# A change to a kernel

A Trainium2 kernel in raw Bass. Each change is traced through the code before it is run; then its result is given, and at the end why.

## The inputs

From the reference program:

~~~python
kernel_name = 'mk_seq_postln_d2_jaxref_r8_4fcd9f'
~~~

The reference program's inputs, by name, type and shape:

~~~text
L0_attn_x: float32 [4, 512, 128]
L0_attn_W_qkv: float32 [384, 128]
L0_attn_W_out: float32 [128, 128]
L0_ffn_shared_w1: float32 [512, 128]
L0_ffn_shared_w2: float32 [128, 512]
L0_ffn_experts_w1: float32 [8, 512, 128]
L0_ffn_experts_w2: float32 [8, 128, 512]
L0_ffn_gate_w: float32 [8, 128]
L1_attn_norm_w: float32 [128]
L1_attn_W_in: float32 [128, 512]
L1_attn_conv_w: float32 [256, 1, 4]
L1_attn_W_x: float32 [256, 96]
L1_attn_W_dt: float32 [64, 256]
L1_attn_b_dt: float32 [256]
L1_attn_A_log: float32 [256, 16]
L1_attn_D_param: float32 [256]
L1_attn_W_out: float32 [256, 128]
L1_ffn_w_router: float32 [128, 8]
L1_ffn_w_gate: float32 [8, 128, 512]
L1_ffn_w_up: float32 [8, 128, 512]
L1_ffn_w_down: float32 [8, 512, 128]
L1_ffn_ws_gate: float32 [128, 512]
L1_ffn_ws_up: float32 [128, 512]
L1_ffn_ws_down: float32 [512, 128]
~~~

## The kernel

This version passes the check below. Parts that the changes do not touch are left out, as marked.

~~~python
import numpy as np
import concourse.bass as bass
from concourse import mybir
from contextlib import ExitStack, contextmanager
F32 = mybir.dt.float32
BF16 = mybir.dt.bfloat16
I32 = mybir.dt.int32
U32 = mybir.dt.uint32
ALU = mybir.AluOpType
ACT = mybir.ActivationFunctionType
AXX = mybir.AxisListType.X
ds = bass.ds
P = 128
D = 128
NB = 4
S = 512
QT = S // P
T = NB * S
NT = T // P
NE = 8
HID = 512
HB = HID // P
ROUTED = (2 * T + NE * (P - 1)) // P
# ... lines 24 to 27 left out
EH = EI // P
# ... lines 29 to 35 left out
NEVER = -3.0e38
class Steps:
    def __init__(self, eng, sem):
        self.eng, self.sem, self.n, self.marks = eng, sem, 0, 0
# ... lines 40 to 43 left out
    def link(self, ins):
        self.mark(ins)
        self.eng.wait_ge(self.sem, self.n)
    @contextmanager
    def loop(self, lo, hi, per):
        base, before = self.n, self.marks
# ... lines 50 to 56 left out
        self.sem, self.base = sem, base
    def at(self, n):
        return self.sem, n + self.base
def build(nc, a, out):
    ctx = ExitStack()
    with ctx:
        def sb(name, shape, dt=F32):
            return ctx.enter_context(nc.sbuf_tensor(name, shape, dt))
        def sem(name):
            return ctx.enter_context(nc.semaphore(name))
# ... lines 67 to 72 left out
        before = sb("before", [P, P])
# ... lines 74 to 76 left out
        w1 = sb("w1", [P, (NE + 1) * HID])
        w2 = sb("w2", [P, (NE + 1) * HID])
        wg = sb("wg", [P, (NE + 1) * HID])
        wu = sb("wu", [P, (NE + 1) * HID])
        wd = sb("wd", [P, (NE + 1) * HID])
# ... lines 82 to 95 left out
        nT_all = sb("nT_all", [P, T])
# ... lines 97 to 104 left out
        logits = sb("logits", [P, NT, NE])
        rank8 = sb("rank8", [P, NE]); rank8i = sb("rank8i", [P, NE], I32)
        slot_row = sb("slot_row", [P, ROUTED]); slot_rowi = sb("slot_rowi", [P, ROUTED], I32)
        eq = sb("eq", [P, NT, NE]); sc = sb("sc", [P, NT, NE]); l2 = sb("l2", [P, NT, NE])
# ... lines 109 to 119 stand in the diff
        lane = sb("lane", [P, PAIRS], BF16); slot_of = sb("slot_of", [P, PAIRS], BF16)
        counti = sb("counti", [P, P], I32); count_up = sb("count_up", [P, P], BF16)
# ... lines 122 to 131 left out
        th, ga, hs, hT = ([wide[:, (2 * j + k) * HID:(2 * j + k + 1) * HID] for k in range(2)] for j in range(4))
        yout = [sb(f"yout{k}", [P, D]) for k in range(4)]
        work = sb("work", [P, 12 * 1024])
# ... lines 135 to 151 left out
        sT = [area(6720 + 2048 * k, HB, S) for k in range(2)]
        base = [wide[:, 0:T], area(0, T)]
# ... lines 154 to 162 left out
        dA = [area(8200 + 1024 * k, EH, S) for k in range(2)]
# ... lines 164 to 174 left out
        ps = ctx.enter_context(nc.psum_tensor("ps", [P, 8, 512], F32))
        def bank(k, n=512):
            return ps[:, k, 0:n]
# ... lines 178 to 184 left out
        def x_seq(b):
            return x_all[:, ds(b * QT * D, QT * D)].rearrange("p (q w) -> p q w", w=D)
        def tiles(ap):
            return ap.rearrange("p (q d) -> p q d", d=D)
# ... lines 189 to 204 left out
        normed_set = layers("normed_set", NB); kept = layers("kept", NB)
# ... lines 206 to 208 left out
        mask_set = layers("mask_set", 1); count_ps = layers("count_ps", 1)
        counts_taken = layers("counts_taken", 1)
# ... lines 211 to 213 left out
        sh_ps = layers("sh_ps", NB * HB); gate_set = layers("gate_set", 0); sT_set = layers("sT_set", NB * HB)
        sy_ps = layers("sy_ps", NB); base_set = layers("base_set", NB)
# ... lines 216 to 219 left out
        hs_set = layers("hs_set", ROUTED); hT_ps = layers("hT_ps", ROUTED)
        hT_set = layers("hT_set", ROUTED); y_ps = layers("y_ps", ROUTED)
# ... lines 222 to 231 left out
        a_set = sem("a_set"); xn_set = sem("xn_set")
# ... lines 233 to 252 left out
        before_ps, tiles_ps = (ps[:, 0, P + k * NT * NE:P + (k + 1) * NT * NE] for k in range(2))
# ... lines 254 to 261 left out
        def _(sp):
# ... lines 263 to 300 left out
            def spread_rows(b):
# ... lines 302 to 306 left out
                for j in range(NS):
# ... lines 308 to 312 left out
                    sp.dma_start(bc_all[j % 4], bc_rows[n:n + 1, :].to_broadcast([P, 2 * S])).then_inc(bc_loaded[j % 4], 16)
# ... lines 314 to 316 left out
            with sp.Fori(0, NB) as b:
                sp.wait_ge(*layer_out[1].at(b + 1))
                sp.dma_start(out[ds(b * S, S), :].rearrange("(q p) d -> p q d", p=P),
                             x_seq(b)).then_inc(out_stored, 16)
            sp.wait_ge(out_stored, 16 * NB)
        @block.tensor
        def _(pe):
            mm_ = nc.tensor.matmul
            tr = nc.tensor.transpose
            pe.wait_ge(ld_att, 64)
            mm_(bank(5, P), wq[:, :], wk[:, :], start=True, stop=True).then_inc(w_ps, 1)
            mm_(bank(6, P), wv[:, :], woT[:, :], start=True, stop=True).then_inc(w_ps, 1)
            pe.wait_ge(consts, 4)
            pe.wait_ge(w_set, 2)
            def project(b):
                pe.wait_ge(xb_loaded, b * 16 + 16)
                for q in range(QT):
                    last = tr(ps[:, 6, q * P:(q + 1) * P], xb[:, q, :], ident[:, :])
                last.then_inc(xbT_ps, 1)
                pe.wait_ge(xbT_set, b + 1)
                mm_(bank(5), wqk[:, :], xbT, start=True, stop=True).then_inc(qm_ps, 1)
# ... lines 338 to 354 stand in the diff
                    mm_(bank(q), qmT[:, q * P:(q + 1) * P], xbT, start=True, stop=True).then_inc(scores_ps, 1)
                pe.wait_ge(v_set, b + 1)
                if not final:
# ... lines 358 to 382 left out
            pe.wait_ge(ld_gate, 32)
# ... lines 384 to 444 stand in the diff
                        expert.clear()
                        return pe.value_load(slot_e[0:1, i:i + 1], min_val=0, max_val=NE * HID)
# ... lines 447 to 449 left out
                def step(m, k):
                    i = m * RING + k
                    x, h, t, y = i + 2, i + 1, i, i - 1
                    if valid(x):
# ... lines 454 to 456 left out
                        tr(bank(0, P), xin[q][:, 0:D], ident[:, :]).then_inc(x_ps[l].sem, 1)
                    if valid(h):
# ... lines 459 to 461 left out
                        wait_pos(pe, hs_set[l], h - 1)
# ... lines 463 to 468 left out
                    if valid(t):
                        p = k % 2
                        pe.wait_ge(*hs_set[l].at(t + 1))
                        wait_pos(pe, hT_set[l], t - 1)
# ... lines 473 to 475 left out
                    if valid(y):
                        p = (k - 1) % 2
                        e = expert_of(y, k - 1)
                        pe.wait_ge(*hT_set[l].at(y + 1))
# ... lines 480 to 487 left out
            pe.wait_ge(diag_set, 2 + EH)
# ... lines 489 to 495 stand in the diff
                    pe.wait_ge(delta_set, x)
                for q in range(QT):
                    last = tr(ps[:, LOOSE[0], q * P:(q + 1) * P], xn[:, q, :], ident[:, :])
                last.then_inc(xn_ps, 1)
            def convolve(x, h):
                pe.wait_ge(xnT_set, x + 1)
# ... lines 502 to 507 stand in the diff
                    last = mm_(bank(LOOSE[h]), w_conv[:, k, h * P:(h + 1) * P], xnT[:, k:k + S], start=(k == 0), stop=(k == KC - 1))
# ... lines 509 to 514 left out
            def project_low(x):
# ... lines 516 to 519 left out
                if x >= 2:
                    pe.wait_ge(*nT_set[1].at(x - 1))
# ... lines 522 to 524 left out
            def project_dt(x):
                pe.wait_ge(dts_set, x + 1)
                if x >= 2:
                    pe.wait_ge(*logits_set[1].at(x - 1))
# ... lines 529 to 602 left out
            for k in (2, 1):
# ... lines 604 to 613 stand in the diff
            steps = Steps(act, act_step)
            def cp(dst, src, **kw):
                return A(dst, src, ACT.Copy, **kw)
            act.wait_ge(w_ps, 1)
            cp(wqk[:, :], bank(5, P)).then_inc(w_set, 1)
            act.wait_ge(w_ps, 2)
            cp(wvo[:, :], bank(6, P)).then_inc(w_set, 1)
            def project(b):
                act.wait_ge(xbT_ps, b + 1)
                cp(xbT, bank(6)).then_inc(xbT_set, 1)
            def values(b):
                act.wait_ge(v_ps, b + 1)
                cp(v_all[:, ds(b * S, S)], bank(6)).then_inc(v_set, 1)
            def router(l, b, k=5):
                act.wait_ge(*nT_ps[l].at(b + 1))
                cp(nT_all[:, b * S:(b + 1) * S], bank(k)).then_inc(nT_set[l].sem, 1)
            def attend(b, first, final):
# ... lines 631 to 641 left out
                for q in range(QT):
                    act.wait_ge(pT_ps, b * QT + (q + 1))
                    cp(pT[q % 2], bank(7)).then_inc(pT_set, 1)
# ... lines 645 to 649 left out
            act.dma_start(w1[:], a["w1"]).then_inc(ld_f0, 16)
            for b in range(1, NB - 1):
# ... lines 652 to 670 stand in the diff
                    A(egap[:, :], gap[:, :], ACT.Exp).then_inc(egap_set[l].sem, 1)
                    if l:
                        act.wait_ge(*gap_set[l].at(2))
                        A(sc[:, :, :], l2[:, :, :], ACT.Exp).then_inc(egap_set[l].sem, 1)
                def step(m, k):
                    i = m * RING + k
                    h, t, y = i + 1, i, i - 1
                    if valid(h):
                        p = (k + 1) % 2
                        act.wait_ge(*h_ps[l].at(h + 1))
                        if l:
                            wait_pos(act, hs_set[l], h - 1)
                            A(th[p], bank(4 + p), ACT.Silu).then_inc(th_set[l].sem, 1)
                        else:
                            wait_pos(act, hT_ps[l], h - 1)
                            A(hs[p], bank(4 + p), ACT.Silu).then_inc(hs_set[l].sem, 1)
                    if valid(t):
# ... lines 688 to 690 left out
                        cp(hT[p], bank(2 + p)).then_inc(hT_set[l].sem, 1)
                    if valid(y):
                        q = (k - 1) % 4
# ... lines 694 to 702 stand in the diff
                for t in range(b * QT, b * QT + QT):
                    last = A(x_tile(t), tile_of(base[1], t), ACT.Identity, bias=pull[:, t:t + 1], scale=inv2[:, 0, t:t + 1])
# ... lines 705 to 707 left out
            A(a_neg[:, :], a_log[:, :], ACT.Exp).then_inc(a_set, 1)
            act.wait_ge(taps_ps, 1)
            cp(w_dt[DTR:DTR + 1, :], ps[DTR:DTR + 1, LOOSE[1], 0:EI]).then_inc(bias_set, 1)
# ... lines 711 to 723 left out
            def take_xnT(x):
                act.wait_ge(xn_ps, x + 1)
                A(xnT[:, KC - 1:KC - 1 + S], bank(LOOSE[0]), ACT.Copy, scale=norm_w[:, 0:1]).then_inc(xnT_set, 1)
# ... lines 727 to 803 left out
            act.preload_act_table(ACT.Exp)
            soft_parts(0)
            soft_log(0)
# ... lines 807 to 816 stand in the diff
        def _(dve):
# ... lines 818 to 823 left out
            def take_logits(l, b, k=6):
                dve.wait_ge(*logit_ps[l].at(b + 1))
                V.tensor_copy(logits[:].rearrange("p t e -> p (t e)")[:, ds(b * QT * NE, QT * NE)],
                              ps[:, k, 0:QT * NE]).then_inc(logits_set[l].sem, 1)
# ... lines 828 to 836 left out
            def norm_apply(l, b):
                dve.wait_ge(*rstd_set[l].at(b + 1))
                for q in range(QT):
                    last = V.tensor_scalar(normed[:, q, :], pre[:, q, :], mv[:, q, 0:1], rstd[:, q:q + 1],
                                           ALU.subtract, ALU.mult)
                last.then_inc(normed_set[l].sem, 1)
# ... lines 843 to 849 stand in the diff
                                                  scalar=rinv[:, q:q + 1], in1=x_tile(b * QT + q),
                                                  op0=ALU.mult, op1=ALU.add)
# ... lines 852 to 857 stand in the diff
                for q in range(QT):
                    dve.wait_ge(scores_ps, b * QT + (q + 1))
                    link(V.reduce_max(mx[:, q:q + 1], bank(q), AXX))
                    V.tensor_scalar(nmx[:, q:q + 1], mx[:, q:q + 1], -SCALE, None, ALU.mult).then_inc(nmax_set, 1)
                if not final:
# ... lines 863 to 870 stand in the diff
            link(V.tensor_copy(rank8[:, :], rank8i[:, :]))
            link(V.tensor_copy(slot_row[:, :], slot_rowi[:, :]))
            link(V.memset(carry[:, :, :], 1.0))
# ... lines 874 to 879 left out
            attend(0, True, False)
# ... lines 881 to 894 stand in the diff
                    return ap.unsqueeze(2).to_broadcast(tok_exp)
                def over_t(ap):
# ... lines 897 to 967 stand in the diff
                    link(V.tensor_tensor(held[:, :], held[:, :], vacant[:, :], ALU.add))
                    link(V.tensor_scalar(held_i[:, :], held[:, :], -1.0, 0.0, ALU.add, ALU.max))
                    link(V.tensor_scalar(source[:, :], held_i[:, :], T - 1, None, ALU.bitwise_and))
# ... lines 971 to 977 stand in the diff
                        link(V.reduce_sum(zsum[:, :], sc[:, :, :], AXX))
                        link(V.tensor_scalar(zsum[:, :], zsum[:, :], 1e-8, 1.0, ALU.mult, ALU.add))
                        link(V.tensor_tensor(den[:, :], zsum[:, :], egap[:, :], ALU.add))
                    else:
# ... lines 982 to 989 stand in the diff
                    if valid(x):
# ... lines 991 to 994 left out
                    if l and valid(h):
                        p = (k + 1) % 2
# ... lines 997 to 1041 stand in the diff
                for k in range(2):
                    for q in range(QT):
                        t = b * QT + q
                        steps.mark(V.scalar_tensor_tensor(out=own[q], in0=tile_of(y_k[k], t), scalar=gates[k][:, t:t + 1],
                                                          in1=own[q], op0=ALU.mult, op1=ALU.add))
# ... lines 1047 to 1052 left out
            def variances(l, g):
# ... lines 1054 to 1057 left out
                V.tensor_scalar(spread[:, 0, first * QT:end * QT], v, LN_EPS, None, ALU.add).then_inc(var_set[l].sem, 1)
            def pull_mean(l, g):
                first, end = GROUPS[l][g]
                own = slice(first * QT, end * QT)
# ... lines 1062 to 1064 left out
            def norm_group(l, g):
                first, end = GROUPS[l][g]
                own = slice(first * QT, end * QT)
                if g == 0:
                    pull_mean(l, g)
                else:
                    dve.wait_ge(*std_set[l].at(g + 1))
                    link(V.tensor_tensor(std_inv[:, own], spread[:, 0, own], inv2[:, 0, own], ALU.mult))
                    V.tensor_tensor(rms[:, own], std_inv[:, own], inv2[:, 1, own], ALU.mult).then_inc(rms_set, 1)
                for b in range(first, end):
                    for t in range(b * QT, b * QT + QT):
                        last = V.tensor_scalar(x_tile(t), tile_of(base[l], t), all_mv[:, t, 0:1], inv2[:, 0, t:t + 1],
                                               ALU.subtract, ALU.mult)
                    last.then_inc(layer_out[l].sem, 1)
            moe(0)
# ... lines 1080 to 1087 stand in the diff
                            w_in[:, 0:EI].unsqueeze(1).to_broadcast([P, KC, EI]), ALU.mult).then_inc(taps_set, 1)
            def hand_over(x):
# ... lines 1090 to 1097 left out
                V.scalar_tensor_tensor(out=delta, in0=ps[:, LOOSE[0]:LOOSE[1] + 1:LOOSE[1] - LOOSE[0], :], scalar=0.0, in1=u2,
                                       op0=ALU.max, op1=ALU.add).then_inc(delta_set, 1)
# ... lines 1100 to 1102 left out
            def gate_sum(b):
                dve.wait_ge(y_sum, b * NS + NS)
                dve.wait_ge(zs_set, b * EH + EH)
                V.tensor_tensor(yg, ps[:, 6:8, :], zs[b % 2], ALU.mult).then_inc(yg_set, 1)
            def add_residual(b):
                dve.wait_ge(o_ps, b + 1)
                if b > 0:
                    dve.wait_ge(*normed_set[1].at(b))
                V.scalar_tensor_tensor(out=pre[:, :, :], in0=x_seq(b), scalar=2.0,
                                       in1=tiles(bank(LOOSE[1])), op0=ALU.mult, op1=ALU.add).then_inc(o_added, 1)
                dve.wait_ge(o_added, b + 1)
                norm_stats(lambda ins: ins.then_inc(stats_set[1].sem, 1))
            def state(n, j, between):
# ... lines 1116 to 1125 left out
                V.tensor_tensor_scan(st[j % 2].rearrange("p h t -> p (h t)"),
                                     dA[j % 2].rearrange("p h t -> p (h t)"),
                                     dbu.rearrange("p h t -> p (h t)"), 0.0,
                                     ALU.mult, ALU.add).then_inc(st_set, 1)
            def states(b):
                after, before = b > 0, b < NB - 1
                for j in range(NS):
                    def between():
                        if after and j == 1:
                            gate_sum(b - 1)
                        if after and j == 4:
                            add_residual(b - 1)
                        if after and j == 10:
                            take_logits(1, b - 1, LOOSE[1])
                    state(b * NS + j, j, between)
                if before:
                    hand_over(b + 1)
                    weigh_input(b + 1)
# ... lines 1144 to 1149 stand in the diff
            norm_group(0, 1)
            hand_over(0)
            weigh_input(0)
            for b in range(NB):
# ... lines 1154 to 1160 stand in the diff
        def _(pool):
            G = nc.gpsimd
# ... lines 1163 to 1167 left out
            G.memset(ones[:, :], 1.0).then_inc(consts, 1)
# ... lines 1169 to 1173 left out
            G.memset(eps[:, 1, :], RMS_EPS).then_inc(consts, 1)
            pool.wait_ge(consts, 4)
            G.memset(dts[DTR:DTR + 1, :], 1.0).then_inc(consts, 1)
            pool.wait_ge(consts, 5)
            G.iota(rank8i[:, :], pattern=[[-1, NE]], base=NE, channel_multiplier=0).then_inc(consts, 1)
            G.iota(counti[:, :], pattern=[[1, P]], base=0, channel_multiplier=0).then_inc(consts, 1)
            G.iota(group_i[:, :], pattern=[[1, PAIRS]], base=0, channel_multiplier=0).then_inc(consts, 1)
            G.iota(row_i[:, :], pattern=[[1, 1]], base=1, channel_multiplier=1).then_inc(consts, 1)
            G.iota(slot_rowi[:, :], pattern=[[P, ROUTED]], base=0, channel_multiplier=0).then_inc(consts, 1)
            def diagonals():
                pool.wait_ge(ld_ss, 16 * 10)
                pool.wait_ge(*kept[0].at(NB))
                pool.wait_ge(*nT_set[0].at(NB))
# ... lines 1187 to 1190 left out
                G.tensor_tensor(bias_diag.rearrange("p (h e) -> p h e", h=EH),
                                ident[:, :].unsqueeze(1).to_broadcast([P, EH, P]),
                                b_dt[:, :].unsqueeze(2).to_broadcast([P, EH, P]), ALU.mult).then_inc(diag_set, 1)
# ... lines 1194 to 1196 left out
            def inverse_std(l, b):
# ... lines 1198 to 1202 left out
                else:
                    link(pw)
                    link(G.tensor_tensor(shift[:, :], mv[:, :, 0], rstd[:, :], ALU.mult))
                    G.tensor_scalar(shift[:, :], shift[:, :], -1.0, None, ALU.mult).then_inc(rstd_set[l].sem, 1)
            def inverse_group(l, g):
                first, end = GROUPS[l][g]
                own = slice(first * QT, end * QT)
# ... lines 1210 to 1215 stand in the diff
                    pool.wait_ge(*normed_set[0].at(b + 1))
                    G.tensor_copy(x_seq(b), normed[:, :, :]).then_inc(kept[0].sem, 1)
# ... lines 1218 to 1220 left out
            def lost_part(x):
# ... lines 1222 to 1224 left out
                G.tensor_tensor(u2, u2, u1, ALU.add).then_inc(soft_fix, 1)
            def states(b):
                for j in range(NS):
# ... lines 1228 to 1232 left out
                    G.tensor_tensor(hc[j % 4], st[j % 2],
                                    bc_all[j % 4][:, S:2 * S].unsqueeze(1).to_broadcast([P, EH, S]), ALU.mult).then_inc(hc_set, 1)
# ... lines 1235 to 1242 left out
                    states(b)
                inverse_std(1, NB - 1)
# ... lines 1245 to 1250 stand in the diff
                    if i < ROUTED:
                        if i >= RING:
# ... lines 1253 to 1261 left out
                                             oob_is_err=False).then_inc(ys_sent[l][y % 4].sem, 16)
            norm_attention()
# ... lines 1264 to 1269 stand in the diff
    import concourse.bacc as bacc
    from concourse.bass_utils import run_bass_kernel_spmd
# ... lines 1272 to 1306 left out
~~~

## The check

Each version is built for the chip and then run in the instruction-level simulator with its race detector on. The run must end, and the outputs must be finite and agree with the reference within bounds. A version can fail by a data race, a semaphore race, a deadlock, NaN or inf, wrong values, a read of memory that it has not written, or a refusal by the build. The simulator fills memory that was never written with NaN and refuses most reads of bytes that still belong to an earlier tile.

## Change 1, to the kernel above

~~~diff
--- before.py
+++ after.py
@@ -109,11 +109,11 @@
         oh = [sb(f"oh{k}", [P, NT, NE]) for k in range(2)]
         mm = [sb(f"mm{k}", [P, NT]) for k in range(2)]
         ms = [sb(f"ms{k}", [P, NT]) for k in range(2)]
-        mask = sb("mask", [P, NT, NE])
+        mask = sb("mask", [P, NE, NT])
         gap = sb("gap", [P, NT]); egap = sb("egap", [P, NT]); den = sb("den", [P, NT]); zsum = sb("zsum", [P, NT])
         gates = [sb(f"gates{k}", [P, NT]) for k in range(2)]
         carry = sb("carry", [P, NE, NT])
-        tot = sb("tot", [P, NE, NT]); incl = sb("incl", [P, NE, NT])
+        incl = sb("incl", [P, NE, NT])
         cnt_i = sb("cnt_i", [P, NE], I32); cnt = sb("cnt", [P, NE]); ends = sb("ends", [P, NE]); offs = sb("offs", [P, NE])
         pos = sb("pos", [P, NT, NE]); posk = sb("posk", [P, NT, NE]); posf = sb("posf", [P, 2, NT])
         posi = sb("posi", [P, PAIRS], I32); lane_i = sb("lane_i", [P, PAIRS], I32); slot_i = sb("slot_i", [P, PAIRS], I32)
@@ -338,17 +338,45 @@
                 for q in range(QT):
                     last = mm_(ps[:, 6, q * P:(q + 1) * P], xbT[:, q * P:(q + 1) * P], wvo[:, :], start=True, stop=True)
                 last.then_inc(v_ps, 1)
-            def router(l, b):
+            def turn_rows(l, b):
                 pe.wait_ge(*normed_set[l].at(b + 1))
                 for q in range(QT):
                     last = tr(ps[:, 5, q * P:(q + 1) * P], normed[:, q, :], ident[:, :])
                 last.then_inc(nT_ps[l].sem, 1)
+            def score_rows(l, b):
                 pe.wait_ge(*nT_set[l].at(b + 1))
                 for q in range(QT):
                     last = mm_(ps[:, 6, q * NE:(q + 1) * NE], nT_all[:, b * S + q * P:b * S + (q + 1) * P], gate[l][:, :],
                                start=True, stop=True)
                 last.then_inc(logit_ps[l].sem, 1)
                 pe.wait_ge(*logits_set[l].at(b + 1))
+            def router(l, b):
+                turn_rows(l, b)
+                score_rows(l, b)
+            def shared_up(l, b, blocks=range(HB)):
+                pe.wait_ge(*nT_set[l].at(b + 1))
+                for j in blocks:
+                    n = b * HB + j
+                    own = slice(NE * HID + j * P, NE * HID + (j + 1) * P)
+                    if l == 0:
+                        if b > 1:
+                            pe.wait_ge(*sT_set[0].at(n - HB + 1))
+                        mm_(bank(4 + j if b else j), w1[:, own], nT_all[:, b * S:(b + 1) * S], start=True, stop=True).then_inc(sh_ps[0].sem, 1)
+                    else:
+                        if n >= 2:
+                            pe.wait_ge(*gate_set[1].at(n - 1))
+                        mm_(bank(4 + j % 2), wg[:, own], nT_all[:, b * S:(b + 1) * S], start=True, stop=True)
+                        mm_(bank(6 + j % 2), wu[:, own], nT_all[:, b * S:(b + 1) * S], start=True, stop=True)\
+                            .then_inc(sh_ps[1].sem, 1)
+            def shared_down(l, b):
+                pe.wait_ge(*sT_set[l].at((b + 1) * HB))
+                if b >= 2:
+                    pe.wait_ge(*base_set[l].at(b - 1))
+                for q in range(QT):
+                    for j in range(HB):
+                        last = mm_(ps[:, 2 + b % 2, q * P:(q + 1) * P], sT[b % 2][:, j, q * P:(q + 1) * P],
+                                   (wd if l else w2)[:, NE * HID + j * D:NE * HID + (j + 1) * D], start=(j == 0), stop=(j == HB - 1))
+                last.then_inc(sy_ps[l].sem, 1)
             def attend(b, first, final):
                 pe.wait_ge(qmT_set, b + 1)
                 for q in range(QT):
@@ -384,61 +412,51 @@
             for b in range(1, NB - 1):
                 attend(b, False, False)
             attend(NB - 1, False, True)
-            router(0, NB - 1)
-            def shared_up(l, b, blocks=range(HB)):
-                pe.wait_ge(*nT_set[l].at(b + 1))
-                for j in blocks:
-                    n = b * HB + j
-                    own = slice(NE * HID + j * P, NE * HID + (j + 1) * P)
-                    if l == 0:
-                        if b > 0:
-                            pe.wait_ge(*sT_set[0].at(n - HB + 1))
-                        mm_(bank(4 + j), w1[:, own], nT_all[:, b * S:(b + 1) * S], start=True, stop=True).then_inc(sh_ps[0].sem, 1)
-                    else:
-                        if n >= 2:
-                            pe.wait_ge(*sT_set[1].at(n - 1))
-                        mm_(bank(4 + j % 2), wg[:, own], nT_all[:, b * S:(b + 1) * S], start=True, stop=True)
-                        mm_(bank(6 + j % 2), wu[:, own], nT_all[:, b * S:(b + 1) * S], start=True, stop=True)\
-                            .then_inc(sh_ps[1].sem, 1)
+            pe.wait_ge(ld_f0, 32)
+            shared_up(0, 0, (0, 1, 2))
+            turn_rows(0, NB - 1)
+            shared_up(0, 0, (3,))
+            score_rows(0, NB - 1)
             def moe(l):
                 wa, wb, wc = ((w1, None, w2), (wg, wu, wd))[l]
                 hbank = (4, 6)
                 pe.wait_ge(*((ld_f0, 32), (ld_f1, 48))[l])
                 def counts():
                     pe.wait_ge(*mask_set[l].at(1))
-                    flat = mask[:, :, :].rearrange("p t e -> p (t e)")
+                    if l == 0:
+                        pe.wait_ge(*sT_set[0].at(HB))
+                    flat = mask[:, :, :].rearrange("p e t -> p (e t)")
                     mm_(before_ps, before[:, :], flat, start=True, stop=True)
                     mm_(tiles_ps, ones[:, :], flat, start=True, stop=True).then_inc(count_ps[l].sem, 1)
-                    pe.wait_ge(*counts_taken[l].at(1))
                 def table():
                     pe.wait_ge(*onehot_set[l].at(1))
                     for g in range(PAIRS):
                         last = mm_(ps[:, 1, 0:2 * ROUTED], lane_oh[:, g, :], marks[:, g, :, :].rearrange("p c s -> p (c s)"),
                                    start=(g == 0), stop=(g == PAIRS - 1))
                     last.then_inc(table_ps[l].sem, 1)
-                def shared_down(b):
-                    pe.wait_ge(*sT_set[l].at((b + 1) * HB))
-                    if b >= 2:
-                        pe.wait_ge(*base_set[l].at(b - 1))
-                    for q in range(QT):
-                        for j in range(HB):
-                            last = mm_(ps[:, 2 + b % 2, q * P:(q + 1) * P], sT[b % 2][:, j, q * P:(q + 1) * P],
-                                       wc[:, NE * HID + j * D:NE * HID + (j + 1) * D], start=(j == 0), stop=(j == HB - 1))
-                    last.then_inc(sy_ps[l].sem, 1)
                 if l == 0:
-                    shared_up(0, 0)
-                shared_up(l, 1, (0, 1))
+                    shared_up(l, 1, (0, 1, 2))
+                else:
+                    shared_up(l, 0, (3,))
                 counts()
-                shared_up(l, 1, (2, 3))
-                shared_down(0)
-                shared_up(l, 2)
-                shared_down(1)
-                shared_up(l, 3)
-                table()
-                shared_down(2)
-                shared_down(3)
+                shared_up(l, 1, (3,) if l == 0 else range(HB))
+                shared_down(l, 0)
+                if l == 0:
+                    shared_up(l, 2)
+                    shared_down(l, 1)
+                    table()
+                    shared_up(l, 3)
+                else:
+                    shared_up(l, 2, (0, 1))
+                    table()
+                    shared_down(l, 1)
                 pe.wait_ge(*expert_set[l].at(1))
-                pe.wait_ge(*base_set[l].at(NB))
+                pe.wait_ge(*counts_taken[l].at(1))
+                pe.wait_ge(*base_set[l].at(2))
+                if l:
+                    pe.wait_ge(*gate_set[1].at(2 * HB + 2))
+                else:
+                    pe.wait_ge(*sT_set[0].at(NB * HB))
                 expert = {}
                 def expert_of(i, k):
                     if isinstance(i, int):
@@ -489,7 +507,10 @@
             for k in range(2):
                 mm_(bank(6 + k), ones[:, :], tap_diag[:, k * 512:(k + 1) * 512], start=True, stop=True)
             mm_(ps[0:DTR + 1, LOOSE[1], 0:EI], ones[:, 0:DTR + 1], bias_diag, start=True, stop=True).then_inc(taps_ps, 1)
-            pe.wait_ge(a_set, 2)
+            pe.wait_ge(*hT_set[0].at(ROUTED))
+            shared_down(0, 2)
+            pe.wait_ge(bias_set, 1)
+            shared_down(0, 3)
             def turn_xn(x):
                 pe.wait_ge(xn_set, x + 1)
                 if x > 0:
@@ -502,6 +523,8 @@
                 if x == 0 and h == 0:
                     pe.wait_ge(taps_set, 1)
                     pe.wait_ge(bias_set, 1)
+                if x == 0 and h == 1:
+                    pe.wait_ge(*base_set[0].at(NB))
                 if h == 1 and x >= 2:
                     pe.wait_ge(o_added, x - 1)
                 for k in range(KC):
@@ -604,10 +627,14 @@
                 add_up(NB * NS - k, NS - k)
             project_out(NB - 1)
             pe.wait_ge(ld_f1, 48)
-            shared_up(1, 0)
+            shared_up(1, 0, (0, 1, 2))
             turn_normed(NB - 1)
             route_out(NB - 1)
             moe(1)
+            shared_up(1, 2, (2, 3))
+            shared_down(1, 2)
+            shared_up(1, 3)
+            shared_down(1, 3)
         @block.scalar
         def _(act):
             A = nc.scalar.activation
@@ -652,19 +679,23 @@
                 attend(b, False, False)
             act.dma_start(w2[:], a["w2"]).then_inc(ld_f0, 16)
             attend(NB - 1, False, True)
-            router(0, NB - 1)
-            def shared_silu(l, b):
-                for j in range(HB):
+            def shared_silu(l, b, blocks=range(HB)):
+                for j in blocks:
                     n = b * HB + j
                     act.wait_ge(*sh_ps[l].at(n + 1))
                     if l == 0:
                         if b >= 2:
                             act.wait_ge(*sy_ps[0].at(b - 1))
-                        A(sT[b % 2][:, j, :], bank(4 + j), ACT.Silu).then_inc(sT_set[0].sem, 1)
+                        A(sT[b % 2][:, j, :], bank(4 + j if b else j), ACT.Silu).then_inc(sT_set[0].sem, 1)
                     else:
                         if n >= 2:
                             act.wait_ge(*sT_set[1].at(n - 1))
-                        A(th[j % 2], bank(4 + j % 2), ACT.Silu).then_inc(gate_set[1].sem, 1)
+                        A(th[j % 2], bank(4 + j % 2), ACT.Silu)
+                        cp(ga[j % 2], bank(6 + j % 2)).then_inc(gate_set[1].sem, 1)
+            act.preload_act_table(ACT.Silu)
+            shared_silu(0, 0, (0, 1, 2))
+            router(0, NB - 1)
+            shared_silu(0, 0, (3,))
             def moe(l):
                 def exp_gaps():
                     act.wait_ge(*gap_set[l].at(1))
@@ -694,9 +725,13 @@
                         act.wait_ge(*y_ps[l].at(y + 1))
                         wait_pos(act, ys_sent[l][q], (m * (RING // 4) + (k - 1) // 4) * 16)
                         cp(yout[q][:, :], bank(1, D)).then_inc(yout_set[l].sem, 1)
-                for b in range(l, NB):
-                    shared_silu(l, b)
+                shared_silu(l, 1)
+                shared_silu(l, 2, (0, 1) if l else range(HB))
                 exp_gaps()
+                if l:
+                    act.wait_ge(*sT_set[1].at(2 * HB + 2))
+                else:
+                    shared_silu(l, 3)
                 slot_steps(act.Fori(0, LOOP_TRIPS), step)
             def last_norm(b):
                 act.wait_ge(pull_set, b + 2)
@@ -807,10 +842,14 @@
             for b in range(NB):
                 states(b)
             act.preload_act_table(ACT.Silu)
-            shared_silu(1, 0)
+            shared_silu(1, 0, (0, 1))
             apply_norm(NB - 1)
             router(1, NB - 1, LOOSE[0])
+            shared_silu(1, 0, (2, 3))
             moe(1)
+            act.wait_ge(*hs_set[1].at(ROUTED))
+            shared_silu(1, 2, (2, 3))
+            shared_silu(1, 3)
             for b in range(NB):
                 last_norm(b)
         @block.vector
@@ -843,7 +882,7 @@
             def reuse(l, b):
                 dve.wait_ge(*xs_stored[l].at(b * 16 + 16))
                 dve.wait_ge(*kept[l].at(b + 1))
-            def attend_norm(b):
+            def attend_norm(b, between=lambda: None):
                 dve.wait_ge(ctx_ps, b * QT + QT)
                 for q in range(QT):
                     last = V.scalar_tensor_tensor(out=pre[:, q, :], in0=ps[:, 4, q * P:(q + 1) * P],
@@ -852,6 +891,7 @@
                 last.then_inc(ctx_added, 1)
                 dve.wait_ge(ctx_added, b + 1)
                 norm_stats(lambda ins: ins.then_inc(stats_set[0].sem, 1))
+                between()
                 norm_apply(0, b)
             ATT_NORM = NORM_STEPS
             def attend(b, first, final):
@@ -863,8 +903,9 @@
                     take_qm(b + 1)
                 if not first:
                     attend_norm(b - 1)
-                    take_logits(0, b - 1)
-                    reuse(0, b - 1)
+                    if not final:
+                        take_logits(0, b - 1)
+                        reuse(0, b - 1)
                 dve.wait_ge(probs_set, b * QT + QT)
                 link(V.reciprocal(rinv, rs))
             dve.wait_ge(consts, 10)
@@ -881,14 +922,33 @@
             for b in range(1, NB - 1):
                 attend(b, False, False)
             attend(NB - 1, False, True)
-            attend_norm(NB - 1)
+            def last_but_one():
+                take_logits(0, NB - 2)
+                reuse(0, NB - 2)
+            EARLY = NT - QT
+            def top_two(t0, t1, done=link):
+                n = t1 - t0
+                own = slice(t0, t1)
+                def over_e(ap):
+                    return ap.unsqueeze(2).to_broadcast([P, n, NE])
+                src = logits
+                for k in range(2):
+                    link(V.reduce_max(mm[k][:, own], src[:, own, :], AXX))
+                    link(V.tensor_tensor(eq[:, own, :], src[:, own, :], over_e(mm[k][:, own]), ALU.is_equal))
+                    link(V.tensor_tensor(sc[:, own, :], eq[:, own, :], rank8[:, :].unsqueeze(1).to_broadcast([P, n, NE]), ALU.mult))
+                    link(V.reduce_max(ms[k][:, own], sc[:, own, :], AXX))
+                    link(V.tensor_tensor(oh[k][:, own, :], sc[:, own, :], over_e(ms[k][:, own]), ALU.is_equal))
+                    if k == 0:
+                        link(V.scalar_tensor_tensor(out=l2[:, own, :].rearrange("p t e -> p (t e)"),
+                                                    in0=oh[0][:, own, :].rearrange("p t e -> p (t e)"), scalar=NEVER,
+                                                    in1=logits[:, own, :].rearrange("p t e -> p (t e)"),
+                                                    op0=ALU.mult, op1=ALU.add))
+                        src = l2
+                done(V.tensor_tensor(mask.rearrange("p e t -> p t e")[:, own, :], oh[0][:, own, :], oh[1][:, own, :], ALU.add))
+            attend_norm(NB - 1, last_but_one)
+            dve.wait_ge(*logits_set[0].at(NB - 1))
+            top_two(0, EARLY)
             take_logits(0, NB - 1)
-            def shared_mult(b, *blocks):
-                for j in blocks:
-                    dve.wait_ge(*gate_set[1].at(b * HB + j + 1))
-                    if b >= 2:
-                        dve.wait_ge(*sy_ps[1].at(b - 1))
-                    V.tensor_tensor(sT[b % 2][:, j, :], th[j % 2], bank(6 + j % 2), ALU.mult).then_inc(sT_set[1].sem, 1)
             def moe(l):
                 tok_exp = [P, NT, NE]
                 def over_e(ap):
@@ -897,71 +957,46 @@
                     return ap.unsqueeze(1).to_broadcast(tok_exp)
                 def routing():
                     dve.wait_ge(*logits_set[l].at(NB))
-                    src = logits
-                    for k in range(2):
-                        link(V.reduce_max(mm[k][:, :], src[:, :, :], AXX))
-                        link(V.tensor_tensor(eq[:, :, :], src[:, :, :], over_e(mm[k][:, :]), ALU.is_equal))
-                        link(V.tensor_tensor(sc[:, :, :], eq[:, :, :], over_t(rank8[:, :]), ALU.mult))
-                        link(V.reduce_max(ms[k][:, :], sc[:, :, :], AXX))
-                        link(V.tensor_tensor(oh[k][:, :, :], sc[:, :, :], over_e(ms[k][:, :]), ALU.is_equal))
-                        if k == 0:
-                            link(V.scalar_tensor_tensor(out=l2[:, :, :].rearrange("p t e -> p (t e)"),
-                                                        in0=oh[0][:, :, :].rearrange("p t e -> p (t e)"), scalar=NEVER,
-                                                        in1=logits[:, :, :].rearrange("p t e -> p (t e)"),
-                                                        op0=ALU.mult, op1=ALU.add))
-                            src = l2
-                        yield
-                    V.tensor_tensor(mask[:, :, :], oh[0][:, :, :], oh[1][:, :, :], ALU.add).then_inc(mask_set[l].sem, 1)
+                    top_two(EARLY, NT, lambda ins: ins.then_inc(mask_set[l].sem, 1))
                     V.tensor_tensor(gap[:, :], mm[1][:, :], mm[0][:, :], ALU.subtract).then_inc(gap_set[l].sem, 1)
                     if l:
                         V.tensor_tensor(l2[:, :, :], logits[:, :, :], over_e(mm[0][:, :]),
                                         ALU.subtract).then_inc(gap_set[l].sem, 1)
-                    yield
                     dve.wait_ge(*count_ps[l].at(1))
-                    link(V.tensor_copy(tot[:, :, :], tiles_ps.rearrange("p (t e) -> p e t", e=NE)))
-                    V.tensor_copy(pos[:, :, :].rearrange("p t e -> p (t e)"), before_ps).then_inc(counts_taken[l].sem, 1)
-                    yield
-                    dve.wait_ge(*counts_taken[l].at(1))
                     flat = "p e t -> p (e t)"
-                    link(V.tensor_tensor_scan(incl[:, :, :].rearrange(flat), carry[:, :, :].rearrange(flat),
-                                              tot[:, :, :].rearrange(flat), 0.0, ALU.mult, ALU.add))
+                    link(V.tensor_tensor_scan(incl[:, :, :].rearrange(flat), carry[:, :, :].rearrange(flat), tiles_ps,
+                                              0.0, ALU.mult, ALU.add))
                     link(V.tensor_scalar(cnt_i[:, :], incl[:, :, NT - 1], float(P - 1), None, ALU.add))
                     link(V.tensor_scalar(cnt_i[:, :], cnt_i[:, :], 7, None, ALU.arith_shift_right))
-                    yield
                     link(V.tensor_scalar(cnt[:, :], cnt_i[:, :], float(P), None, ALU.mult))
                     link(V.tensor_tensor_scan(ends[:, :], ones[:, 0:NE], cnt[:, :], 0.0, ALU.mult, ALU.add))
                     link(V.tensor_tensor(offs[:, :], ends[:, :], cnt[:, :], ALU.subtract))
-                    link(V.tensor_tensor(incl[:, :, :], incl[:, :, :], tot[:, :, :], ALU.subtract))
-                    link(V.tensor_tensor(pos[:, :, :], incl[:, :, :].rearrange("p e t -> p t e"),
-                                         pos[:, :, :], ALU.add))
-                    yield
+                    link(V.tensor_tensor(incl[:, :, :].rearrange(flat), incl[:, :, :].rearrange(flat), tiles_ps, ALU.subtract))
+                    V.tensor_tensor(pos[:, :, :], incl[:, :, :].rearrange("p e t -> p t e"),
+                                    before_ps.rearrange("p (e t) -> p t e", e=NE), ALU.add).then_inc(counts_taken[l].sem, 1)
+                    dve.wait_ge(*counts_taken[l].at(1))
                     link(V.tensor_tensor(pos[:, :, :], pos[:, :, :], over_t(offs[:, :]), ALU.add))
                     for k in range(2):
                         link(V.tensor_tensor(posk[:, :, :], pos[:, :, :], oh[k][:, :, :], ALU.mult))
                         link(V.reduce_sum(posf[:, k, :], posk[:, :, :], AXX))
-                    yield
                     link(V.tensor_copy(posi[:, :], posf[:, :, :].rearrange("p k t -> p (k t)")))
                     V.tensor_scalar(lane_i[:, :], posi[:, :], P - 1, None, ALU.bitwise_and)
                     link(V.tensor_scalar(slot_i[:, :], posi[:, :], 7, None, ALU.arith_shift_right))
                     V.tensor_copy(lane[:, :], lane_i[:, :])
                     link(V.tensor_copy(slot_of[:, :], slot_i[:, :]))
-                    yield
                     by_lane, by_slot = [P, PAIRS, P], [P, PAIRS, ROUTED]
                     link(V.tensor_tensor(slot_oh, slot_of[:, :].unsqueeze(2).to_broadcast(by_slot),
                                          count_up[:, 0:ROUTED].unsqueeze(1).to_broadcast(by_slot), ALU.is_equal))
                     V.tensor_tensor(marks[:, :, 0, :], slot_oh, group_no[:, :].unsqueeze(2).to_broadcast(by_slot), ALU.mult)
                     V.tensor_scalar(marks[:, :, 1, :], slot_oh, row_no[:, 0:1], None, ALU.mult)
-                    yield
                     V.tensor_tensor(lane_oh, lane[:, :].unsqueeze(2).to_broadcast(by_lane),
                                     count_up[:, :].unsqueeze(1).to_broadcast(by_lane), ALU.is_equal).then_inc(onehot_set[l].sem, 1)
-                    yield
                     shp = [P, ROUTED, NE]
                     link(V.tensor_tensor(past[:, :, :], slot_row[:, :].unsqueeze(2).to_broadcast(shp),
                                          ends[:, :].unsqueeze(1).to_broadcast(shp), ALU.is_ge))
                     link(V.reduce_sum(slot_ef[:, :], past[:, :, :], AXX))
                     V.tensor_scalar(slot_e[:, :], slot_ef[:, :], float(NE - 1), float(HID),
                                     ALU.min, ALU.mult).then_inc(expert_set[l].sem, 1)
-                    yield
                     dve.wait_ge(*table_ps[l].at(1))
                     V.tensor_copy(vacant[:, :], ps[:, 1, ROUTED:2 * ROUTED])
                     link(V.tensor_scalar(held[:, :], ps[:, 1, 0:ROUTED], float(P), None, ALU.mult))
@@ -971,7 +1006,7 @@
                     link(V.tensor_scalar(vacant[:, :], held[:, :], 0.0, float(BACK), ALU.is_equal, ALU.mult))
                     V.scalar_tensor_tensor(out=dest[:, :], in0=held[:, :], scalar=-1.0, in1=vacant[:, :],
                                            op0=ALU.add, op1=ALU.add).then_inc(idx_set[l].sem, 1)
-                    yield
+                def gating():
                     dve.wait_ge(*egap_set[l].at(1))
                     if l:
                         dve.wait_ge(*egap_set[l].at(2))
@@ -982,8 +1017,6 @@
                         link(V.tensor_scalar(den[:, :], egap[:, :], 1.0, None, ALU.add))
                     link(V.reciprocal(gates[0][:, :], den[:, :]))
                     link(V.tensor_tensor(gates[1][:, :], gates[0][:, :], egap[:, :], ALU.mult))
-                    yield
-                route = routing()
                 def step(m, k):
                     i = m * RING + k
                     x, h = i + 2, i + 1
@@ -997,45 +1030,25 @@
                         dve.wait_ge(*th_set[l].at(h + 1))
                         wait_pos(dve, hT_ps[l], h - 1)
                         V.tensor_tensor(hs[p], th[p], bank(6 + p), ALU.mult).then_inc(hs_set[l].sem, 1)
-                def add_base(b):
-                    dve.wait_ge(*sy_ps[l].at(b + 1))
-                    dve.wait_ge(*(normed_set if l else kept)[l].at(b + 1))
-                    V.tensor_tensor(tiles(base[l][:, b * S:(b + 1) * S]), x_seq(b), tiles(bank(2 + b % 2)),
-                                    ALU.add).then_inc(base_set[l].sem, 1)
-                def go_on(n=1):
-                    for _ in range(n):
-                        next(route)
-                def mult(b, *blocks):
-                    if l:
-                        shared_mult(b, *blocks)
-                go_on(3)
-                mult(1, 0, 1)
-                go_on(3)
-                mult(1, 2, 3)
-                go_on()
-                if l:
-                    add_base(0)
-                go_on(2)
-                mult(2, 0, 1)
-                go_on()
-                if l == 0:
-                    add_base(0)
-                mult(2, 2, 3)
-                add_base(1)
-                go_on()
-                mult(3, 0, 1, 2, 3)
-                go_on()
-                add_base(2)
-                add_base(3)
-                go_on()
+                routing()
+                add_base(l, 0)
+                add_base(l, 1)
+                gating()
                 slot_steps(dve.Fori(0, LOOP_TRIPS), step)
                 if l:
                     for b in range(NB):
+                        if b >= 2:
+                            add_base(l, b)
                         combine(l, b)
                         variances(l, b)
                         if b:
                             pull_mean(l, b - 1)
                     pull_mean(l, NB - 1)
+            def add_base(l, b):
+                dve.wait_ge(*sy_ps[l].at(b + 1))
+                dve.wait_ge(*(normed_set if l else kept)[l].at(b + 1))
+                V.tensor_tensor(tiles(base[l][:, b * S:(b + 1) * S]), x_seq(b), tiles(bank(2 + b % 2)),
+                                ALU.add).then_inc(base_set[l].sem, 1)
             def combine(l, b):
                 own = [tile_of(base[l], b * QT + q) for q in range(QT)]
                 dve.wait_ge(*gathered[l][b % 2].at((b // 2 + 1) * 32))
@@ -1080,8 +1093,6 @@
             reuse(0, NB - 1)
             dve.wait_ge(a_set, 1)
             link(V.tensor_scalar(a_neg[:, :], a_neg[:, :], -1.0, None, ALU.mult))
-            link(V.memset(dA[0][:, 1, 0:1], 0.0))
-            V.memset(dA[1][:, 1, 0:1], 0.0).then_inc(a_set, 1)
             dve.wait_ge(taps_ps, 1)
             V.memset(xnT[:, 0:KC - 1], 0.0)
             V.tensor_tensor(w_conv[:, :, :], ps[:, 6:8, :].rearrange("p b (k e) -> p (b k) e", e=EI),
@@ -1144,6 +1155,11 @@
             combine(0, 0)
             variances(0, 0)
             norm_group(0, 0)
+            add_base(0, 2)
+            add_base(0, 3)
+            dve.wait_ge(*sy_ps[0].at(NB))
+            link(V.memset(dA[0][:, 1, 0:1], 0.0))
+            V.memset(dA[1][:, 1, 0:1], 0.0).then_inc(a_set, 1)
             for b in range(1, NB):
                 combine(0, b)
             variances(0, 1)
@@ -1154,7 +1170,8 @@
                 states(b)
             gate_sum(NB - 1)
             add_residual(NB - 1)
-            shared_mult(0, *range(HB))
+            dve.wait_ge(*logits_set[1].at(NB - 1))
+            top_two(0, EARLY)
             take_logits(1, NB - 1, LOOSE[1])
             moe(1)
         @block.gpsimd
@@ -1210,6 +1227,12 @@
                 pool.wait_ge(*var_set[l].at(g + 1))
                 some = slice(0, 2 - l)
                 G.tensor_tensor(inv2[:, some, own], spread[:, some, own], half[:, some, own], ALU.pow).then_inc(std_set[l].sem, 1)
+            def shared_mult(b, blocks=range(HB)):
+                for j in blocks:
+                    pool.wait_ge(*gate_set[1].at(b * HB + j + 1))
+                    if b >= 2:
+                        pool.wait_ge(*sy_ps[1].at(b - 1))
+                    G.tensor_tensor(sT[b % 2][:, j, :], th[j % 2], ga[j % 2], ALU.mult).then_inc(sT_set[1].sem, 1)
             def norm_attention():
                 def one(b):
                     inverse_std(0, b)
@@ -1245,6 +1268,10 @@
             def moe(l):
                 if l == 0:
                     diagonals()
+                else:
+                    shared_mult(0)
+                    shared_mult(1)
+                    shared_mult(2, (0, 1))
                 pool.wait_ge(*idx_set[l].at(1))
                 pool.wait_ge(*xs_stored[l].at(16 * NB))
                 for i in range(ROUTED + RING):
@@ -1264,6 +1291,8 @@
             moe(0)
             state_space()
             moe(1)
+            shared_mult(2, (2, 3))
+            shared_mult(3)
             for g in range(NB):
                 inverse_group(1, g)
 def kernel(**inputs):
~~~

### Trace

1. Hunks in order.
   - `mask` becomes [P, NE, NT]; `tot` goes.
   - PE: `router` splits into `turn_rows`/`score_rows`. `shared_up` moves up and `shared_down` moves out of `moe`; layer 0 b=0 uses banks 0-3, layer 1 waits on `gate_set`.
   - PE main: three blocks of shared_up(0,0) before the last turn. `moe` is reordered, with new waits before the slot loop. shared_down(0,2) and (0,3) move after it; `a_set` 2 goes; convolve gains a `base_set` wait. Layer 1 finishes shared work after its loop.
   - ACT: `shared_silu` takes blocks and copies the up half to `ga`; calls move.
   - DVE: `between`, `last_but_one`, `top_two`; `shared_mult` goes; routing is one piece reading PSUM; `add_base` moves; dA memsets move later.
   - Pool: `shared_mult` on th, ga, sT.

2. Mask layout. The write is `mask.rearrange("p e t -> p t e")[:, own, :]`; PE flattens "p e t -> p (e t)". NT=16, NE=8, so 128 columns in expert-major order. `tiles_ps` is then directly the scan's order, matching `carry` and `incl`. `before_ps.rearrange("p (e t) -> p t e", e=NE)` restores token order. Each new DVE op has one PSUM tensor input: scan, subtract, final add. Legal and the same arithmetic.

3. Lifetime of bank 0. Counts occupy columns 128..383. DVE's last read carries `counts_taken`, and PE waits on it before the slot loop transposes into bank 0. Between them PE writes banks 1 to 7 only. In layer 0, is bank 0 still being read as shared_up j=0? `pe.wait_ge(*sT_set[0].at(HB))` in `counts` closes it, and bank 1 for `table` too.

4. Early shared_up(0,0,(0,1,2)) into banks 0, 1, 2, which held scores. The maxima precede `nmax_set`. The readers of scores are DVE maxima and, in left-out lines, the ACT exponentials producing the probabilities PE transposes. PE issues shared_up after its own attend(3), whose context uses those probabilities. Bank 4 holds context, untouched by j=3 (bank 3). shared_up(0,1) writes banks 4, 5, 6 only after turn_rows waited `normed_set` 4, and score_rows waited `nT_set` 4 and `logits_set` 4.

5. shared_up(0,b): b=2, n=8 waits sT 5, that is b=1 j=0 done; b=3, n=12 waits 9. b=1 follows the waits of step 4. shared_silu(0,2) waits sy 1, and PE issues down 0 before up 2. shared_silu(0,3) waits sy 2, down 1 issued before up 3. No cycle: ACT's exp_gaps needs only DVE's gap, and DVE's counts need PE's `counts`, issued before.

6. DVE final attend. take_logits(0,2) now follows `dve.wait_ge(ctx_ps, b * QT + QT)` with b=3. Does PE wait for `logits_set` 3 before issuing context 3? The place of the router call inside PE attend is left out. If it stands before context, both stall; if after, it flows. The printed lines show no cycle. The reuse waits still stand before norm_apply overwrites `normed`, since `between()` is called first. PE's turn of normed(2) is behind logit_ps 3, also waited there.

7. top_two(0,12). Who wrote logits 0..11? take_logits for b=0..2, covered by `dve.wait_ge(*logits_set[0].at(NB - 1))`. The second call waits `logits_set` 4. Inside, each dependent op follows a link. `mask_set` comes from the second mask write, the first being linked. `gap` reads all of mm, each part linked. In layer 1 the early call overwrites mask, oh, mm long after layer 0's `counts_taken`.

8. Layer 1 gates. ACT issues Silu into th, then `cp(ga...)` with the increment. Both outputs are signalled by the later op; ScalarE is strict FIFO per the Trainium skill's page "PSUM — Partial Sum Buffer", but that states issue. Is completion of the first implied? The kernel's `marks` writes are likewise signalled by the later `onehot_set` op on DVE, which shows how the checker treats this on DVE; no stated rule covers ACT. The following copy is 512 columns long, so the Silu has drained. Residual doubt is small.

9. Run by hand. PE n=0,1 free; n=2 waits gate 1. ACT does n=0,1, then the last router. Then n=2 waits sT 1 from Pool, which reaches `shared_mult(0)` after state_space. Pool's state work needs nothing from those later ACT items. PE n=3 waits gate 2, already present. n=4 waits gate 3: bank 4's last user n=2 is finished. n=7 waits gate 6; shared_down 0 waits sT 4. n=8, 9 wait gates 7, 8. Pool n=8 waits sy 1, issued earlier. ACT n=9 waits sT 8. No circular wait.

10. Entry to the layer-1 loop. PE waits gate 10, so banks 4-7 are read out, and base 2, so banks 2 and 3 are free. ACT waits sT 10, so Pool has read th before reuse. Exit: PE's last y waited for hT of slot 38, hence for hs and the reads of banks 4-7. ACT waits `hs_set` ROUTED before writing th. sT[0] blocks 2, 3 wait sy 1; sT[1] for b=3 waits sy 2. shared_down(1,2) into bank 2 waits sT 12, whose last increments follow ACT's post-loop silu and so its hT copies. Closed.

11. Pool operands th, ga, sT are SBUF, which GpSimd can reach; it could not read bank 6, and the copy avoids that. th and ga occupy wide 0..2047, which base[0] also held; layer 0 norms ended before the states. ga was already declared, and its placement is unchanged.

12. Layer 0 tail. shared_down(0,2) waits hT ROUTED, base 1; (0,3) waits `bias_set` and base 2, protecting ACT's read of LOOSE[1]. DVE's memset of dA[0][:,1,0] lies at work column 8200+512=8712, inside sT[0] (6720..8767). It now follows `dve.wait_ge(*sy_ps[0].at(NB))`. ACT's dA depends on convolution, whose h=1 for x=0 waits `base_set` 4. Do other buffers written after the loop (xnT, w_conv, y gathers) overlap sT columns 6720..10815? Their areas are left out. LOOSE's value is also left out; if LOOSE[0] were 2, turn_xn(0) could meet add_base(0,2). The printed wait on h==1 alone points to only LOOSE[1] sharing.

13. Removed `a_set` 2 on PE. The memset value is used by DVE's own scan, after `a_set` work in DVE order and many semaphore-linked steps. DVE before it needs sy 4 from PE, which needs bias_set from ACT, itself after taps_ps. No cycle in printed lines.

14. base values for b=2,3. Layer 0: added after norm_group(0,0) and before combine(0,1..3); x_seq(2), x_seq(3) are not yet normalised, as group 0 is only b=0 (combine(0,0) alone precedes it). Layer 1: add_base(b) directly before combine(b). Sums are unchanged.

15. Weighing. No printed line yields a fault. The riskiest access is the extended life of sT over layer 0's loop; its visible overlap with dA is closed by `dve.wait_ge(*sy_ps[0].at(NB))` and convolve's `base_set` wait. Remaining risk is a race in unseen areas or the unseen router position. Forecast: it should pass.

Verdict before the run: it passes the check (chance of passing: 73 in 100).

### Result

The version failed with a data race.

~~~text
RaceCondition: Single-core race (core 0)
READ(work) without proper synchronization with prior op WRITE(work) which is DVE instruction #681, but this READ is only synchronized with DVE instructions through #677.
Prior Instruction I-5581 : DVE TensorTensor wait:S[normed_set]>=7 out=[dt.float32@work_set+1024:[[12288, 128], [1, 512]]] in=[dt.float32@x_all_set+1024:[[2048, 128], [1, 512]], dt.float32@ps_set+1024:[[4096, 128], [1, 512]]] op=AluOpType.add  update:S[base_set]++1
Current Instruction I-5583 : DVE TensorScalarPtr wait:S[gathered0]>=128 out=[dt.float32@work_set+1024:[[12288, 128], [1, 128]]] in=[dt.float32@w1_set+1024:[[4608, 128], [1, 128]], dt.float32@gates0_set+8:[[16, 128], [1, 1]], dt.float32@work_set+1024:[[12288, 128], [1, 128]]] op0=AluOpType.mult reverse0=False op1=AluOpType.add reverse1=False apply_transpose=False is_tensor_scalar_addr=False is_scalar_tensor_tensor=True is_tensor_tensor_scan=False negate_second_output=False  update:S[dve_step]++1
~~~

## Trying a fix

The current instruction I-5583 is the first multiply-add of `combine(1, 2)`. It reads columns 1024..1151 of `work`, inside the 1024..1535 that I-5581, `add_base(1, 2)`, writes. That write is DVE #681, and the read is ordered only through #677. `add_base` increments `base_set`, but `combine` waits only on `gathered`, here 128. Queue order does not make a Vector result visible. Formerly all four sums preceded the linked gate arithmetic; the new `if b >= 2:` call puts blocks 2 and 3 directly before their readers. A repair can make DVE wait for that block's `base_set` count before `combine`. One wait in the loop serves both blocks. In layer 0, linked operations still stand between every `add_base` and its `combine`.

~~~diff
--- before.py
+++ after.py
@@ -1040,4 +1040,5 @@
                         if b >= 2:
                             add_base(l, b)
+                            dve.wait_ge(*base_set[l].at(b + 1))
                         combine(l, b)
                         variances(l, b)
~~~

The counts are layer 1's 3 and 4 for b=2 and b=3, each supplied by the `add_base` just issued, so the wait cannot stall on a later increment. The next increment comes after the previous wait in DVE order. Each `combine` then reads finished sums. A race in the final shared blocks or in left-out areas, hidden by this first error, remains possible but looks unlikely. Chance of passing: 86 in 100.

The patched version passed the check.

The run confirms that the missing wait was the only fault the check found; the patched version was not run on a chip. The patch cures the fault: the wait reaches the sum that `combine` reads. It adds one wait between `add_base` and `combine` for each of layer 1's blocks 2 and 3, and keeps the whole of the change. The same wait could stand at the end of `add_base`, where it would order every block.

## Why change 1 failed

A DVE read of bytes that an earlier DVE instruction wrote needs a wait that reaches that write or a later DVE instruction, or an explicit drain between the two. The Trainium skill's VectorE page says that the DRAIN is no such fence.

Harm on a chip is unclear. The skill measured staleness in a writer's tail and in [P,1] scalars, removed by one intervening DVE op. Here the immediate reader takes the first quarter of the columns.

The trace in hindsight. Step 14 went wrong. It wrote "Layer 1: add_base(b) directly before combine(b). Sums are unchanged." It checked values and left the order of the read unexamined. The printed `add_base` ends in `.then_inc(base_set[l].sem, 1)` with no `link`, and the removed order `add_base(2)`, `add_base(3)`, `go_on()` showed that linked work had stood between. Step 14 was also silent on what orders layer 0's b=2 and 3; `link(V.memset(dA[0][:, 1, 0:1], 0.0))` does.

Step 8 doubted one increment for the Silu and the copy. The patched version keeps that pair and passed, but the stated ground, that a long copy means the Silu has drained, was not supported by a cited rule. Step 12 inferred `LOOSE` from the place of a wait, which is a hint and not a proof. Step 15's "No printed line yields a fault" falls with step 14.

To carry over. When a DVE write is moved next to its DVE reader, look for a wait between them that reaches that write's increment or a later DVE one, or for an explicit drain; program order, and a wait on a semaphore whose increment does not depend on that write, do not supply the order.
